# A change to a kernel

A Trainium2 kernel in raw Bass. Each change is traced through the code before it is run; then its result is given, and at the end why.

## The inputs

From the reference program:

~~~python
kernel_name = 'mk_macaron_d1_jaxref_r4_1d248c'
_drawn_inputs = setup_inputs
def setup_inputs(seed: int=0):
    np.random.seed(seed)
    _w = jnp.asarray
    def _L0_attn_setup():
        import jax, jax.numpy as jnp
        import numpy as np
        import math
        B, S, D = (4, 512, 256)
        H = 16
        HD = D // H
        DL = 64
        LAMBDA_DECAY = 0.01
        key = jax.random.key(seed)
        ks = jax.random.split(key, 8)
        sc = lambda fan_in: 1.0 / math.sqrt(fan_in)
        return {'x': jax.random.normal(ks[0], (B, S, D), dtype=jnp.float32), 'W_q': jax.random.normal(ks[1], (D, D), dtype=jnp.float32) * sc(D), 'W_k': jax.random.normal(ks[2], (D, D), dtype=jnp.float32) * sc(D), 'W_v': jax.random.normal(ks[3], (D, D), dtype=jnp.float32) * sc(D), 'W_o': jax.random.normal(ks[4], (D, D), dtype=jnp.float32) * sc(D), 'W_down_kv': jax.random.normal(ks[5], (D, DL), dtype=jnp.float32) * sc(D), 'W_up_k': jax.random.normal(ks[6], (DL, D), dtype=jnp.float32) * sc(DL), 'W_up_v': jax.random.normal(ks[7], (DL, D), dtype=jnp.float32) * sc(DL)}
    _L0_attn_in = _L0_attn_setup()
    def _L0_ffn_setup():
        import jax, jax.numpy as jnp
        import numpy as np
        EMBED = 256
        NUM_EXPERTS = 8
        TOP_K = 2
        key = jax.random.key(seed)
        ks = jax.random.split(key, 6)
        scale = EMBED ** (-0.5)
        return {'x': jax.random.normal(ks[0], (4, 1024, EMBED), jnp.float32), 'router_w': jax.random.normal(ks[1], (EMBED, NUM_EXPERTS), jnp.float32) * scale, 'router_b': jnp.zeros((NUM_EXPERTS,), jnp.float32), 'we_gate': jax.random.normal(ks[2], (NUM_EXPERTS, EMBED, EMBED), jnp.float32) * scale, 'we_up': jax.random.normal(ks[3], (NUM_EXPERTS, EMBED, EMBED), jnp.float32) * scale, 'we_down': jax.random.normal(ks[4], (NUM_EXPERTS, EMBED, EMBED), jnp.float32) * scale}
    _L0_ffn_in = _L0_ffn_setup()
    _d = {'L0_attn_x': _L0_attn_in['x'], 'L0_attn_W_q': _L0_attn_in['W_q'], 'L0_attn_W_k': _L0_attn_in['W_k'], 'L0_attn_W_v': _L0_attn_in['W_v'], 'L0_attn_W_o': _L0_attn_in['W_o'], 'L0_attn_W_down_kv': _L0_attn_in['W_down_kv'], 'L0_attn_W_up_k': _L0_attn_in['W_up_k'], 'L0_attn_W_up_v': _L0_attn_in['W_up_v'], 'L0_ffn_router_w': _L0_ffn_in['router_w'], 'L0_ffn_router_b': _L0_ffn_in['router_b'], 'L0_ffn_we_gate': _L0_ffn_in['we_gate'], 'L0_ffn_we_up': _L0_ffn_in['we_up'], 'L0_ffn_we_down': _L0_ffn_in['we_down']}
    _x0 = _d['L0_attn_x']
    _d['L0_attn_x'] = jax.random.normal(jax.random.fold_in(jax.random.key(seed), 1), (16, 1024, 256), dtype=_x0.dtype)
    del _x0
    return _d
def setup_inputs(seed=0):
    import zlib
    import numpy as np
    out = dict(_drawn_inputs(seed))
    spreads = {'L0_ffn_router_b': (0.0, 0.1)}
    factors = {}
    for name, (base, spread) in spreads.items():
        noise = np.random.default_rng([zlib.crc32(name.encode()), seed]).standard_normal(out[name].shape)
        drawn = base * np.exp(spread * noise) if base else spread * noise
        out[name] = jnp.asarray(drawn.astype(out[name].dtype))
    for name, factor in factors.items():
        out[name] = (out[name] * factor).astype(out[name].dtype)
    return out
~~~

## The kernel

This version passes the check below. Parts that the changes do not touch are left out, as marked.

~~~python
import concourse.bass as bass
from concourse import mybir
from contextlib import ExitStack
import numpy as np
F32 = mybir.dt.float32
BF16 = mybir.dt.bfloat16
F32R = mybir.dt.float32r
I32 = mybir.dt.int32
U32 = mybir.dt.uint32
ACT = mybir.ActivationFunctionType
ALU = mybir.AluOpType
AX = mybir.AxisListType
D = 256
S = 1024
# ... lines 15 to 18 left out
B = 16
# ... lines 20 to 26 left out
        self.engine, self.met = engine, {}
    def wait_ge(self, sem, n):
        if n > self.met.get(id(sem), 0):
            self.met[id(sem)] = n
            self.engine.wait_ge(sem, n)
class Signal:
    def __init__(self, sem, base):
        self.sem, self.base = sem, base
    def at(self, n):
        return self.sem, (self.base + n if n > 0 else 0)
class Signals:
    def __init__(self, nc, ctx):
        self.nc, self.ctx, self.sems, self.value = nc, ctx, {}, {}
    def new(self, name, total):
        if name not in self.sems:
            self.sems[name] = self.ctx.enter_context(self.nc.semaphore(name))
            self.value[name] = 0
        s = Signal(self.sems[name], self.value[name])
        self.value[name] += total
        return s
    def ring(self, name, totals):
        return [self.new(f"{name}{i}", n) for i, n in enumerate(totals)]
    def ends(self):
        return [(self.sems[k], v) for k, v in self.value.items()]
class Steps:
    def __init__(self, sem):
        self.sem, self.n = sem, 0
    def end(self, instruction):
        instruction.then_inc(self.sem, 1)
        self.n += 1
        return self.sem, self.n
def fence(w, ends):
    for sem, n in ends:
# ... lines 60 to 62 left out
class Moe:
    XB, Z, NX, NYB, CBF = 8, 4, 8, 6, 3
    def __init__(self, nc, sig, NT, xin, out, xs, ys, cst, w, begin, tag, tables=None, cuts=()):
# ... lines 66 to 76 left out
        NG, NB, Z, XB, NX, NYB, CBF = self.NG, self.NB, self.Z, self.XB, self.NX, self.NYB, self.CBF
        ctx = ExitStack()
        def sb(name, shape, dt=F32):
            return ctx.enter_context(nc.sbuf_tensor(tag + name, shape, dt))
# ... lines 81 to 84 left out
        self.ident = sb("ident", [128, 128])
# ... lines 86 to 91 left out
        self.P, self.EX, self.M = sb("P", [128, NT, 2]), sb("EX", [128, NT, 2]), sb("M", [128, NT, 2])
        self.X = sb("X", [128, XB, 4, D])
        self.xT = sb("xT", [128, Z, 2, 512])
        self.st, self.mv = sb("st", [128, Z, 4, 6]), sb("mv", [128, Z, 4, 2])
        self.ve, self.sq, self.rs = sb("ve", [128, Z, 4]), sb("sq", [128, Z, 4]), sb("rs", [128, Z, 4])
# ... lines 97 to 122 left out
        self.x_in = sig.ring("m_x_in", [16 * n for n in shares_of(NG, XB)])
# ... lines 124 to 129 left out
        self.var, self.root, self.normed = (sig.new("m_" + n, NG) for n in ("var", "root", "normed"))
# ... lines 131 to 135 left out
        self.rows, self.gate_diff, self.gate_exp, self.gates = (
            sig.new("m_" + n, 1) for n in ("rows", "gate_diff", "gate_exp", "gates"))
# ... lines 138 to 165 left out
    def sync(self, e, w):
        XB, NG, NX, NYB, NB = self.XB, self.NG, self.NX, self.NYB, self.NB
        fence(w, self.begin)
        for dst, src in ((self.ident[:], self.cst["ident"]), (self.trif[:], self.cst["tri"]),
                         (self.misc[:], self.cst["misc"]), (self.jf[:], self.cst["jf"]),
                         (self.rw[:], self.wt["rw"].rearrange("(k p) n -> p k n", p=128)),
                         (self.rb[:], self.wt["rb"].rearrange("(o n) -> o n", o=1).to_broadcast([128, E]))):
# ... lines 173 to 229 left out
        if not self.tables:
            late = range(self.cuts[-2], NG)
            for q in range(len(late) + 2):
                combine(late, q)
    def tensor(self, e, w, bank):
        NG, NB, Z = self.NG, self.NB, self.Z
# ... lines 236 to 309 left out
    def scalar(self, e, w, bank):
        NG, NB, Z = self.NG, self.NB, self.Z
# ... lines 312 to 347 left out
    def vector(self, e, w, bank, own):
# ... lines 349 to 359 left out
        for g in range(NG + 4):
# ... lines 361 to 404 left out
            if 0 <= (i := g - 1) < NG:
                z, xb = i % Z, i % self.XB
                sq, rs, ve = self.sq[:, z, :], self.rs[:, z, :], self.ve[:, z, :]
# ... lines 408 to 479 left out
        def add(groups, q):
# ... lines 481 to 513 left out
        if not self.tables:
            late = range(self.cuts[-2], NG)
            for q in range(len(late) + 2):
                add(late, q)
    def split_weight(self, e, w, i):
        dst = self.shares[i][1]
        w.wait_ge(*self.w_hi.at(i + 1))
        e.tensor_tensor(dst[1], self.wst[:, i % 2], dst[0].bitcast(F32), ALU.subtract).then_inc(self.w_lo.sem, 1)
    def results(self, e, w, own):
        P, T1, G = self.P, self.T1, self.G
        for x in range(E):
            for p in range(self.NH):
                tt = slice(4 * self.cuts[p], 4 * self.cuts[p + 1])
# ... lines 527 to 539 left out
    def gpsimd(self, e, w):
        NG = self.NG
        fence(w, self.begin)
        for g in range(NG):
            xb = g % self.XB
            w.wait_ge(*self.placed.at(g + 1))
            for t in range(4):
                for k in range(2):
                    e.indirect_dma_start(self.xs, bass.IndirectOffsetOnAxis(ap=self.idx[:, xb, t, k:k + 1], axis=0),
                                         self.X[:, xb, t, :], None).then_inc(self.scattered[xb].sem, 16)
        def gather(groups, q, blocks):
            for g in self.stage(groups, q)[0]:
                z = g % self.CBF
                for i in range(self.NYB):
                    w.wait_ge(*self.y_out[i].at(16 * shares_of(blocks, self.NYB)[i]))
                w.wait_ge(*self.rows.at(1))
                w.wait_ge(*self.added.at(g - self.CBF + 1))
                for t in range(4):
                    for k in range(2):
                        e.indirect_dma_start(
                            self.Y[:, z, 2 * t + k, :], None, self.ys[0:128 * blocks, :],
                            bass.IndirectOffsetOnAxis(ap=self.yi[:, 4 * g + t, k:k + 1], axis=0)).then_inc(self.y_in[z].sem, 16)
        if not self.tables:
            for j in range(self.NB + 2):
                if (q := self.early_at(j)) is not None:
                    gather(range(self.cuts[1]), q, self.NB0)
            for q in self.early_rest():
                gather(range(self.cuts[1]), q, self.NB0)
            late = range(self.cuts[-2], NG)
# ... lines 569 to 575 stand in the diff
        self.parts, self.mdram, self.cst, self.w, self.begin = parts, mdram, cst, w, begin
        self.NPAIR = NPAIR = B * H // 2
        NS, NP = self.NS, self.NP
        ctx = ExitStack()
        def sb(name, shape, dt=F32):
            return ctx.enter_context(nc.sbuf_tensor("at_" + name, shape, dt))
        self.qst, self.kst = sb("qst", [128, NS, 2, S], F32R), sb("kst", [128, NS, 2, S], F32R)
        self.P, self.Sd = sb("P", [128, NP, 512]), sb("Sd", [128, 4, 8, 128])
# ... lines 584 to 590 stand in the diff
        self.res, self.ob = sb("res", [128, 2, 512]), sb("ob", [128, 2, 512])
        self.ident, self.Dm = sb("ident", [128, 128]), sb("Dm", [128, 128])
        self.decay = sb("decay", [128, 2, S])
        self.wq, self.wk, self.wo = sb("wq", [128, 2, D]), sb("wk", [128, 2, D]), sb("wo", [128, 2, D])
        self.wd, self.wuk, self.wuv = sb("wd", [128, 2, DL]), sb("wuk", [DL, D]), sb("wuv", [DL, D])
# ... lines 596 to 598 left out
        self.st, self.mv = sb("st", [128, 6]), sb("mv", [128, 8, 2])
        self.ve, self.sq, self.rs = sb("ve", [128, 8]), sb("sq", [128, 8]), sb("rs", [128, 8])
        self.mx, self.mab = sb("mx", [128, 2, 2, 56]), sb("mab", [128, 2, 16])
        self.m = sb("m", [128, 2, 16])
        self.mT, self.mp = sb("mT", [16, 2, 128]), sb("mp", [16, 2, 2, 128], F32R)
        self.yib, self.gab = sb("yib", [128, 8, 2], U32), sb("gab", [128, 8, 2])
        self.rows = self.xT[:].rearrange("p k (t d) -> p (k t) d", d=D)
        ctx.close()
        self.plan = list(self.order())
# ... lines 608 to 614 stand in the diff
        self.ones_set, self.v_ones, self.v_zero = (sig.new("a_" + n, 1) for n in ("ones_set", "v_ones", "v_zero"))
        self.w_ready = sig.new("a_w_ready", 2)
# ... lines 617 to 633 stand in the diff
                    return
                yield item
# ... lines 636 to 670 stand in the diff
        if b == 0:
            yield ("load", 0)
        for half in range(2):
            yield ("gather", b, half)
            yield from [None] * 10
# ... lines 676 to 702 left out
    def norm_order(self, p):
# ... lines 704 to 709 left out
        for ch in range(2):
            for k in range(2):
                yield from (None, ("oturn", b, ch, k))
            for t2 in range(2 * ch, 2 * ch + 2):
                yield from (None, ("out", b, t2), None, ("sum", b, t2))
                if t2 < 2:
                    yield ("res", b, t2 + 2)
    def number(self):
        self.unit = {}
        for item in self.plan:
# ... lines 720 to 727 stand in the diff
        return self.taken.at(self.unit[item] + 1)
# ... lines 729 to 735 stand in the diff
        runs = [(0, o, 128 * o + 128, 896 - 128 * o, 1), (896 - 128 * o, o + 1, 0, 128 * o + 128, 0)]
        out = []
        for col, t, key, n, side in runs:
            for c0 in (0, 512):
# ... lines 740 to 743 left out
    def turned_pieces(self, kb, qh):
        out = []
        for q0, n, side in ((0, 128 * kb, 0), (128 * kb + 128, 896 - 128 * kb, 1)):
            a, z = max(q0, 512 * qh), min(q0 + n, 512 * qh + 512)
            if z > a:
                out.append((a, z - a, side))
        return out
    def sync(self, e, w):
        NS, wt, cst = self.NS, self.w, self.cst
        fence(w, self.begin)
        def fold(a):
            return a.rearrange("(k p) n -> p k n", p=128)
        for dst, src in ((self.ident[:], cst["ident"]), (self.decay[:, 0], cst["decn"]), (self.decay[:, 1], cst["decp"]),
# ... lines 757 to 759 left out
            e.dma_start(dst, src).then_inc(self.loaded.sem, 16)
        for kind, *at in self.plan:
            if kind == "load":
                b = at[0]
                if b:
                    w.wait_ge(*self.full("turn", b - 1, 1, 1))
                    w.wait_ge(*self.added.at(2 * b))
                e.dma_start(self.XR[:], self.x0[b].rearrange("(t p) d -> p t d", p=128)).then_inc(self.x_in.sem, 16)
                e.dma_start(self.yib[:], self.tables[0][:, 8 * b:8 * b + 8, :]).then_inc(self.x_in.sem, 16)
                e.dma_start(self.gab[:], self.tables[1][:, 8 * b:8 * b + 8, :]).then_inc(self.x_in.sem, 16)
            if kind == "keep":
                b = at[0]
                w.wait_ge(*self.added.at(2 * b + 2))
                e.dma_start(self.x1[b].rearrange("(t p) d -> p t d", p=128), self.XR[:]).then_inc(self.x1_out.sem, 16)
            if kind == "send":
                b, i = at
                of, hf, ch = i // 4, i // 2 % 2, i % 2
                if b >= 2:
                    for s in range(NS):
                        w.wait_ge(*self.stacked[s].at(192 * len(range(s, 8 * (b - 1), NS))))
# ... lines 780 to 791 stand in the diff
                    for tile, of, part in ((self.kst, 1, (0, 1, 0)), (self.qst, 0, (0, 0, 1))):
                        for r, c in enumerate(part):
                            row = 64 * hh + 16 * r
                            e.dma_start(tile[row:row + 16, s].bitcast(F32), self.parts[b % 2, of, c, h]).then_inc(self.stacked[s].sem, 16)
            if kind == "msend":
# ... lines 797 to 799 left out
                e.dma_start(self.mdram[z], self.mp[:, z].bitcast(F32)).then_inc(self.m_out.sem, 16)
                w.wait_ge(*self.m_out.at(16 * (p + 1)))
                for hh in (1, 0):
                    for v in range(2):
                        e.dma_start(self.qst[64 * hh + 48:64 * hh + 50, s, v, :].bitcast(F32).rearrange("c (t q) -> c t q", q=128),
                                    self.mdram[z, 8 * hh:8 * hh + 8].rearrange("t c q -> c t q")).then_inc(self.m_rows[s].sem, 16)
            if kind == "res":
                b, t2 = at
                w.wait_ge(*self.x1_out.at(16 * (b + 1)))
# ... lines 809 to 816 left out
    def tensor(self, e, w, ps, bank):
        NS, NP, V = self.NS, self.NP, bank[7]
# ... lines 819 to 821 left out
        def scores(n, o, z):
            s, r = n // 2 % NS, 64 * (n % 2)
            w.wait_ge(*self.stacked[s].at(192 * (n // 2 // NS + 1)))
            w.wait_ge(*self.s_read.at(z - 1))
            ins = None
            for col, t, key, ln, side in self.score_pieces(o):
                if ins:
                    yield
# ... lines 830 to 848 stand in the diff
            if item in self.unit:
                a = self.unit[item]
                to = bank[4 + a % 3]
                w.wait_ge(*self.taken.at(a - 2))
            if kind == "weight" and at[0] < 2:
# ... lines 854 to 856 left out
                ins.then_inc(self.filled.sem, 1)
            if kind == "weight" and at[0] == 2:
# ... lines 859 to 863 left out
                ins.then_inc(self.filled.sem, 1)
            if kind == "turn":
                b, ch, k = at
                w.wait_ge(*self.normed.at(b + 1))
# ... lines 868 to 900 left out
            if kind == "norm":
# ... lines 902 to 905 left out
                ins.then_inc(self.filled.sem, 1)
            if kind == "oturn":
                b, ch, k = at
                w.wait_ge(*self.shared.at(8 * b + 8))
                for t in range(4):
                    ins = e.transpose(to[:, 128 * t:128 * t + 128], self.OT[:, 4 * ch + t, 128 * k:128 * k + 128], self.ident[:])
                ins.then_inc(self.filled.sem, 1)
            if kind == "out":
                b, t2 = at
                w.wait_ge(*self.result("oturn", b, t2 // 2, 1))
                for j in range(2):
                    t = 2 * (t2 % 2) + j
                    for k in range(2):
                        ins = e.matmul(to[:, D * j:D * j + D], self.OF[:, k, 128 * t:128 * t + 128], self.wo[:, k, :],
                                       start=(k == 0), stop=(k == 1))
# ... lines 921 to 936 stand in the diff
                w.wait_ge(*self.result("values", b, 3))
                w.wait_ge(*self.v_ones.at(1))
# ... lines 939 to 945 stand in the diff
                                 start=(kb == 0), stop=(kb == 7)).then_inc(self.weighed.sem, 1)
    def scalar(self, e, w, bank):
        NP = self.NP
        fence(w, self.begin)
        for item in self.plan:
            kind, *at = item
            if item in self.unit:
                a = self.unit[item]
                of = bank[4 + a % 3]
                w.wait_ge(*self.filled.at(a + 1))
            if kind == "weight" and at[0] < 2:
                e.activation(self.wT.rearrange("p (j i q) -> p j i q", j=2, i=2)[:, :, at[0], :],
                             of[:, 0:256].rearrange("p (j q) -> p j q", j=2), ACT.Copy).then_inc(self.taken.sem, 1)
            if kind == "weight" and at[0] == 2:
                e.activation(self.wkv[:], of[:, 0:128].rearrange("p (k n) -> p k n", k=2), ACT.Copy).then_inc(self.taken.sem, 1)
            if kind == "root":
                b = at[0]
                w.wait_ge(*self.var.at(b + 1))
                e.activation(self.sq[:], self.ve[:], ACT.Sqrt).then_inc(self.root.sem, 1)
            if kind == "turn":
                b, ch, k = at
                w.wait_ge(*self.added.at(2 * b + 2))
                if b:
                    w.wait_ge(*self.full("values", b - 1, 3))
                e.activation(self.xT[:, k, 512 * ch:512 * ch + 512], of, ACT.Copy).then_inc(self.taken.sem, 1)
            if kind == "latent":
                b, ch = at
                e.activation(self.lat[:, 512 * ch:512 * ch + 512], of[0:DL, :], ACT.Copy).then_inc(self.taken.sem, 1)
            if kind == "project":
                b, i = at
                w.wait_ge(*self.scaled.at(8 * b + i))
                e.activation(self.qr[:], of, ACT.Copy).then_inc(self.taken.sem, 1)
# ... lines 978 to 985 stand in the diff
                    w.wait_ge(*self.weighed.at(256 * (b - 1)))
                e.activation(self.V[:, b % 2, 2 * t2:2 * t2 + 2, :, 0:16], of.rearrange("p (t h d) -> p t h d", t=2, h=H), ACT.Copy).then_inc(self.taken.sem, 1)
            if kind == "mturn":
                p = at[0]
                w.wait_ge(*self.m_out.at(16 * (p - 1)))
                e.activation(self.mp[:, p % 2, 0, :], of[0:16, 0:128], ACT.Copy, scale=-1.0)
                e.activation(self.mT[:, p % 2, :], of[0:16, 0:128], ACT.Copy, scale=-1.0).then_inc(self.taken.sem, 1)
            if kind == "norm":
                p = at[0]
                w.wait_ge(*self.shared.at(p - 1))
                e.activation(self.On[:, p % 2], of, ACT.Copy).then_inc(self.taken.sem, 1)
            if kind == "oturn":
                b, ch, k = at
                if ch or b:
                    w.wait_ge(*self.full("out", b if ch else b - 1, 1 if ch else 3))
                e.activation(self.OF[:, k, :], of, ACT.Copy).then_inc(self.taken.sem, 1)
            if kind == "out":
                b, t2 = at
# ... lines 1004 to 1014 stand in the diff
                w.wait_ge(*(self.full("norm", p - 2) if p >= 2 else self.result("weight", 2)))
                e.activation(self.Ou[:, p % 2], bank[7], ACT.Copy).then_inc(self.ou_copied.sem, 1)
    def vector(self, e, w, ps, bank, own):
        XR, sq, rs, ve, mv = self.XR, self.sq, self.rs, self.ve, self.mv
        fence(w, self.begin)
        for r in (32, 96):
            ins = e.memset(self.kst[r:r + 32, :, :, :].bitcast(F32), 1.0)
        ins.then_inc(self.ones_set.sem, 1)
        e.memset(self.V[:, :, :, :, 16:17], 1.0).then_inc(self.v_ones.sem, 1)
        e.memset(bank[7], 0.0).then_inc(self.v_zero.sem, 1)
        w.wait_ge(*self.loaded.at(176))
        e.tensor_tensor(self.wk[:], self.wk[:], self.wv, ALU.add).then_inc(self.w_ready.sem, 1)
# ... lines 1027 to 1045 stand in the diff
                if t:
                    w.wait_ge(*last)
                k = own.end(e.bn_stats(self.st[:], XR[:, t, :]))
                w.wait_ge(*k)
                last = own.end(e.bn_aggr(mv[:, t, :], self.st[:]))
            if kind == "var":
                w.wait_ge(*last)
                e.tensor_scalar_add(ve[:], mv[:, :, 1], EPS).then_inc(self.var.sem, 1)
            if kind == "newton":
                b = at[0]
                w.wait_ge(*self.root.at(b + 1))
                k = own.end(e.reciprocal(rs[:], sq[:]))
                w.wait_ge(*k)
                k = own.end(e.tensor_tensor(sq[:], rs[:], rs[:], ALU.mult))
                w.wait_ge(*k)
                k = own.end(e.tensor_tensor(sq[:], sq[:], ve[:], ALU.mult))
# ... lines 1062 to 1093 stand in the diff
                w.wait_ge(*last_fold)
                k = own.end(e.tensor_reduce(self.mab[:, 0, :], self.mx[:, p % 2].rearrange("p h (t k) -> p (h t) k", k=7), op=ALU.max, axis=AX.X))
                w.wait_ge(*k)
                w.wait_ge(*self.shifted.at(2 * (p - 1)))
                if p >= 2:
                    w.wait_ge(*self.full("mturn", p - 2))
# ... lines 1100 to 1118 stand in the diff
        for kind, *at in self.plan:
            if kind == "gather":
                b, half = at
                w.wait_ge(*self.x_in.at(48 * (b + 1)))
                w.wait_ge(*self.added.at(2 * b + half))
                if b:
                    w.wait_ge(*self.full("values", b - 1, 3))
                for t in range(4):
# ... lines 1127 to 1132 stand in the diff
                w.wait_ge(*self.result("project", b, i))
                w.wait_ge(*self.q_lo.at(8 * b + i))
                e.tensor_tensor(qs[:], self.qr[:].rearrange("p (o t) -> p o t", o=1).to_broadcast([128, 2, 512]),
                                self.decay[:, :, 512 * ch:512 * ch + 512], ALU.mult).then_inc(self.scaled.sem, 1)
# ... lines 1137 to 1143 stand in the diff
                w.wait_ge(*self.m_max.at(p + 1))
                sd = self.Sd[:, n % 4]
                e.tensor_tensor(sd, sd, self.m[:, p % 2, 8 * hh:8 * hh + 8].rearrange("p (t o) -> p t o", o=1).to_broadcast([128, 8, 128]),
                                ALU.subtract).then_inc(self.shifted.sem, 1)
            if kind == "mlo":
                p = at[0]
                w.wait_ge(*self.result("mturn", p))
                e.tensor_tensor(self.mp[:, p % 2, 1, :], self.mT[:, p % 2, :], self.mp[:, p % 2, 0, :].bitcast(F32), ALU.subtract).then_inc(self.m_parts.sem, 1)
            if kind == "sum":
                b, t2 = at
                w.wait_ge(*self.result("out", b, t2))
                w.wait_ge(*self.res_in[t2 % 2].at(16 * (2 * b + t2 // 2 + 1)))
                e.tensor_tensor(self.ob[:, t2 % 2], self.ob[:, t2 % 2], self.res[:, t2 % 2], ALU.add).then_inc(self.summed.sem, 1)
# ... lines 1157 to 1170 left out
def program(nc, a, cst, out):
    x, wq, wk, wv, wo, wdn, wuk, wuv, rw, rb, eg, eu, ed = a
    NT = B * S // 128
    with ExitStack() as ctx:
        ps = ctx.enter_context(nc.psum_tensor("psum", [128, 4096], F32))
        bank = [ps[:, 512 * i:512 * i + 512] for i in range(8)]
# ... lines 1177 to 1181 left out
        mdram = nc.dram_tensor("mdram", [2, 16, 2, 128], F32).ap()
        tables = [nc.dram_tensor(f"table{i}", [128, NT, 2], dt).ap() for i, dt in enumerate((U32, F32))]
        we = {"rw": rw, "rb": rb, "g": eg, "u": eu, "d": ed}
        wa = {"q": wq, "k": wk, "v": wv, "o": wo, "down": wdn, "upk": wuk, "upv": wuv}
        def flat(t):
# ... lines 1187 to 1192 stand in the diff
        block = ctx.enter_context(nc.Block())
        @block.sync
        def _(e):
            w = Waits(e)
# ... lines 1197 to 1214 left out
        def _(e):
            w = Waits(e)
            m1.tensor(e, w, bank)
            att.tensor(e, w, ps, bank)
            m2.tensor(e, w, bank)
        @block.gpsimd
# ... lines 1221 to 1227 stand in the diff
    from concourse.bass_utils import run_bass_kernel_spmd as _run
    nc = _bacc.Bacc("TRN2", target_bir_lowering=False, num_devices=1)
    arrays, args = {}, []
    for name in _INS:
        v = np.ascontiguousarray(inputs[name])
        arrays[f"in_{name}"] = v
        args.append(nc.dram_tensor(f"in_{name}", v.shape, mybir.dt.from_np(v.dtype), kind="ExternalInput").ap())
    cst = {}
    for name, v in consts().items():
        arrays[f"const_{name}"] = v
        cst[name] = nc.dram_tensor(f"const_{name}", v.shape, F32, kind="ExternalInput").ap()
# ... lines 1239 to 1242 left out
~~~

## The check

Each version is built for the chip and then run in the instruction-level simulator with its race detector on. The run must end, and the outputs must be finite and agree with the reference within bounds. A version can fail by a data race, a semaphore race, a deadlock, NaN or inf, wrong values, a read of memory that it has not written, or a refusal by the build. The simulator fills memory that was never written with NaN and refuses most reads of bytes that still belong to an earlier tile.

## Change 1, to the kernel above

~~~diff
--- before.py
+++ after.py
@@ -569,7 +569,7 @@
             for q in range(len(late) + 2):
                 gather(late, q, self.NB)
 class Attention:
-    NS, NP, LEAD, DIAG = 3, 8, 6, 7
+    NS, NP, LEAD, DIAG = 3, 8, 3, 7
     ORDER = (0, 1, 2, 7, 3, 4, 5, 6)
     def __init__(self, nc, sig, x0, ys, tables, x1, x2, parts, mdram, cst, w, begin):
         self.nc, self.x0, self.ys, self.tables, self.x1, self.x2 = nc, x0, ys, tables, x1, x2
@@ -584,7 +584,7 @@
         self.V = sb("V", [128, 2, 8, H, 17])
         self.XR, self.xT, self.lat = sb("XR", [128, 8, D]), sb("xT", [128, 2, S]), sb("lat", [DL, S])
         self.qr, self.qs = sb("qr", [128, 512]), sb("qs", [128, 2, 512])
-        self.hl = sb("hl", [128, 2, 2, 512], F32R)
+        self.hl = sb("hl", [128, 2, 2, 2, 512], F32R)
         self.OT, self.OF = sb("OT", [128, 8, D]), sb("OF", [128, 2, 512])
         self.Ou, self.On = sb("Ou", [128, 2, 512]), sb("On", [128, 2, 512])
         self.rc = sb("rc", [128, 4, 4])
@@ -608,7 +608,7 @@
         self.number()
         self.loaded, self.x_in = sig.new("a_loaded", 16 * 11), sig.new("a_x_in", 48 * B)
         self.y_in, self.x1_out = sig.new("a_y_in", 256 * B), sig.new("a_x1_out", 16 * B)
-        self.m_out, self.parts_out = sig.new("a_m_out", 16 * NPAIR), sig.new("a_parts_out", 32 * 8 * B)
+        self.m_out, self.parts_out = sig.new("a_m_out", 16 * NPAIR), sig.ring("a_parts_out", [32 * 4 * B] * 2)
         self.stacked = sig.ring("a_stacked", [192 * n for n in shares_of(NPAIR, NS)])
         self.m_rows = sig.ring("a_m_rows", [64 * n for n in shares_of(NPAIR, NS)])
         self.res_in, self.res_out = sig.ring("a_res_in", [32 * B] * 2), sig.ring("a_res_out", [32 * B] * 2)
@@ -617,17 +617,19 @@
         self.added, self.var, self.root, self.normed = (sig.new("a_" + n, B * k) for n, k in (("added", 2), ("var", 1), ("root", 1), ("normed", 1)))
         self.scaled, self.q_hi, self.q_lo = (sig.new("a_" + n, 8 * B) for n in ("scaled", "q_hi", "q_lo"))
         self.filled, self.taken = sig.new("a_filled", len(self.unit)), sig.new("a_taken", len(self.unit))
+        self.near = sig.new("a_near", 16 * NPAIR)
         self.s_filled, self.s_read = sig.new("a_s_filled", 16 * NPAIR), sig.new("a_s_read", 16 * NPAIR)
         self.shifted = sig.new("a_shifted", 2 * NPAIR)
         self.m_max, self.m_parts = sig.new("a_m_max", NPAIR), sig.new("a_m_parts", NPAIR)
         self.weighed, self.ou_copied, self.shared = sig.new("a_weighed", 32 * NPAIR), sig.new("a_ou_copied", NPAIR), sig.new("a_shared", NPAIR)
+        self.spread, self.inverse = sig.new("a_spread", B), sig.new("a_inverse", NPAIR)
         self.summed = sig.new("a_summed", 4 * B)
     def order(self):
         NPAIR, LEAD = self.NPAIR, self.LEAD
         yield from (("weight", 0), ("weight", 1), ("weight", 2))
         yield from (i for f in (self.gather_order, self.prep_order) for i in f(0) if i)
         ahead = [i for b in range(1, B) for i in ((b, self.gather_order(b)), (b, self.prep_order(b)))]
-        late, after, folding = [], [], 0
+        late, after = [], []
         def advance(queue):
             for item in queue[0][1]:
                 if item is None:
@@ -636,35 +638,36 @@
             queue.pop(0)
         for p in range(2):
             yield ("stack", p)
-        for s in range(-16 - LEAD, 16 * NPAIR + 4):
-            p, kb, half = s // 16, s % 16 // 2, s % 2
-            while after and after[0][0] <= s:
-                yield after.pop(0)[1]
-            if half and 0 < s - 1 <= 16 * NPAIR:
-                wp, wk = divmod((s - 1) // 2 - 1, 8)
+        for s in range(-8 - LEAD, 8 * NPAIR + 2):
+            p, kb = divmod(s, 8)
+            if kb == 0 and 2 <= p + 2 < NPAIR:
+                while ahead and ahead[0][0] <= (p + 2) // 8:
+                    yield from advance(ahead)
+                yield ("stack", p + 2)
+            z = s + 8 + LEAD
+            score = (z // 8, self.ORDER[z % 8]) if z < 8 * NPAIR else None
+            turn = (p, kb) if 0 <= s < 8 * NPAIR else None
+            if score or turn:
+                yield ("step", score, turn)
+            if score and score[1] == self.DIAG:
+                yield ("fold", score[0])
+            if score and z % 8 == 7:
+                yield ("max", score[0])
+                yield ("sub", 2 * score[0] + 1)
+            if 0 < s <= 8 * NPAIR:
+                wp, wk = divmod(s - 1, 8)
                 yield ("W", wp, wk)
                 if wk == 7:
                     late.append((wp, self.norm_order(wp)))
-            if s % 16 == 1 and 2 <= p + 2 < NPAIR:
-                while ahead and ahead[0][0] <= (p + 2) // 8:
-                    yield from advance(ahead)
-                yield ("stack", p + 2)
-            if late and (s % 2 == 0 or not ahead or s < 128 * (ahead[0][0] - 1)):
-                yield from advance(late)
-            elif ahead and s >= 128 * (ahead[0][0] - 1):
-                yield from advance(ahead)
-            z = s + 16 + LEAD
-            score = (2 * (z // 16) + z % 2, self.ORDER[z % 16 // 2]) if z < 16 * NPAIR else None
-            turn = (p, kb, 1 - half) if 0 <= s < 16 * NPAIR else None
-            if score or turn:
-                yield ("step", score, turn)
-            if folding:
-                yield ("fold", folding - 1)
-            folding = score[0] + 1 if score and score[1] == self.DIAG else 0
-            if score and z % 16 == 15:
-                yield ("max", z // 16)
-                yield ("sub", score[0])
-                after += [(s + 3, ("mturn", z // 16)), (s + 3, ("mlo", z // 16)), (s + 3, ("sub", score[0] - 1)), (s + 3, ("msend", z // 16))]
+            if after and after[0][0] <= s:
+                p_max = after.pop(0)[1]
+                yield from (("mturn", p_max), ("mlo", p_max), ("sub", 2 * p_max), ("msend", p_max))
+            if score and z % 8 == 7:
+                after.append((s + 1, score[0]))
+            for turn_of in ((late, ahead), (ahead, late)):
+                queue = next((q for q in turn_of if q and (q is late or s >= 64 * (q[0][0] - 1))), None)
+                if queue:
+                    yield from advance(queue)
         for _b, items in late:
             yield from (i for i in items if i)
     def gather_order(self, b):
@@ -720,8 +723,10 @@
             if item[0] in ("weight", "turn", "latent", "project", "values", "mturn", "norm", "oturn", "out"):
                 self.unit[item] = len(self.unit)
             if item[0] == "step" and item[2]:
-                for qh in range(2):
-                    self.unit["T", *item[2], qh] = len(self.unit)
+                p, kb = item[2]
+                for hh in (1, 0):
+                    for qh in (1 - kb // 4, kb // 4):
+                        self.unit["T", p, kb, hh, qh] = len(self.unit)
     def full(self, *item):
         return self.filled.at(self.unit[item] + 1)
     def result(self, *item):
@@ -729,7 +734,7 @@
     def ended(self, p):
         return self.full("T", p, 7, 0, 1) if p >= 0 else self.filled.at(0)
     def p_slot(self, p, kb, hh, qh):
-        return 32 * p + 4 * kb + 2 * (1 - hh) + qh
+        return 32 * p + 4 * kb + 2 * (1 - hh) + (qh ^ 1 - kb // 4)
     def score_pieces(self, o):
         if o == self.DIAG:
             return [(128 * t, t, 128 * t, 128, 0) for t in range(8)]
@@ -780,12 +785,13 @@
                 w.wait_ge(*self.q_lo.at(8 * b + i + 1))
                 for c in range(2):
                     dst = self.parts[b % 2, of, c, 8 * hf:8 * hf + 8].rearrange("h d v t -> (h d) v t")[:, :, 512 * ch:512 * ch + 512]
-                    e.dma_start(dst, self.hl[:, :, c, :].bitcast(F32)).then_inc(self.parts_out.sem, 16)
+                    e.dma_start(dst, self.hl[:, i % 2, :, c, :].bitcast(F32)).then_inc(self.parts_out[i % 2].sem, 16)
             if kind == "stack":
                 p = at[0]
                 b, s = p // 8, p % NS
                 w.wait_ge(*self.ones_set.at(1))
-                w.wait_ge(*self.parts_out.at(32 * 8 * (b + 1)))
+                for i in range(2):
+                    w.wait_ge(*self.parts_out[i].at(32 * 4 * (b + 1)))
                 w.wait_ge(*self.ended(p - NS))
                 for hh in range(2):
                     h = 2 * (p % 8) + hh
@@ -830,19 +836,28 @@
                 ins = e.matmul(ps[:, 1024 * (z % 2) + col:1024 * (z % 2) + col + ln], self.qst[r:r + 48, s, side, 128 * t:128 * t + 128],
                                self.kst[r:r + 48, s, 1 - side, key:key + ln], start=True, stop=True)
             ins.then_inc(self.s_filled.sem, 1)
+        def diagonal(p, kb, hh, r):
+            a, c = self.unit["T", p, kb, hh, kb // 4], 128 * (kb % 4)
+            return e.transpose(bank[4 + a % 3][:, c + r:c + r + 64], self.Sd[r:r + 64, (2 * p + hh) % 4, kb, :], self.ident[r:r + 64, r:r + 64])
         def turned(p, kb, hh):
-            s, r = p % NS, 64 * hh
+            s, r, d = p % NS, 64 * hh, kb // 4
+            far, near = (self.unit["T", p, kb, hh, qh] for qh in (1 - d, d))
             w.wait_ge(*self.m_rows[s].at(64 * (p // NS + 1)))
-            for qh in range(2):
-                a = self.unit["T", p, kb, hh, qh]
-                w.wait_ge(*self.taken.at(a - 2))
+            w.wait_ge(*self.taken.at(near - 2))
+            w.wait_ge(*self.shifted.at(2 * p + 2 - hh))
+            diagonal(p, kb, hh, r)
+            yield
+            for unit, qh in ((near, d), (far, 1 - d)):
                 runs = self.turned_pieces(kb, qh)
                 for q0, ln, side in runs:
-                    ins = e.matmul(bank[4 + a % 3][:, q0 - 512 * qh:q0 - 512 * qh + ln], self.kst[r:r + 50, s, side, 128 * kb:128 * kb + 128],
+                    ins = e.matmul(bank[4 + unit % 3][:, q0 - 512 * qh:q0 - 512 * qh + ln], self.kst[r:r + 50, s, side, 128 * kb:128 * kb + 128],
                                    self.qst[r:r + 50, s, 1 - side, q0:q0 + ln], start=True, stop=True)
                     if q0 == runs[-1][0]:
-                        ins.then_inc(self.filled.sem, 1)
+                        ins.then_inc(self.near.sem if unit == near else self.filled.sem, 1)
                     yield
+        def rest(p, kb, hh):
+            w.wait_ge(*self.near.at(16 * p + 2 * kb + 2 - hh))
+            diagonal(p, kb, hh, 64 - 64 * hh).then_inc(self.filled.sem, 1)
         z = 0
         for item in self.plan:
             kind, *at = item
@@ -921,16 +936,15 @@
                 ins.then_inc(self.filled.sem, 1)
             if kind == "step":
                 score, turn = at
+                for hh in range(2):
+                    work = ([scores(2 * score[0] + hh, score[1], z + hh)] if score else []) + ([turned(*turn, 1 - hh)] if turn else [])
+                    if turn and hh:
+                        rest(*turn, 1)
+                    while work:
+                        work = [g for g in work if next(g, 1) != 1]
                 if turn:
-                    p, kb, hh = turn
-                    a = self.unit["T", p, kb, hh, kb // 4]
-                    w.wait_ge(*self.shifted.at(2 * p + 2 - hh))
-                    w.wait_ge(*self.taken.at(a - 2))
-                    e.transpose(bank[4 + a % 3][:, 128 * (kb % 4):128 * (kb % 4) + 128], self.Sd[:, (2 * p + hh) % 4, kb, :], self.ident[:])
-                work = ([scores(*score, z)] if score else []) + ([turned(*turn)] if turn else [])
-                z += 1 if score else 0
-                while work:
-                    work = [g for g in work if next(g, 1) != 1]
+                    rest(*turn, 0)
+                z += 2 if score else 0
             if kind == "W":
                 p, kb = at
                 b = p // 8
@@ -939,7 +953,7 @@
                 w.wait_ge(*self.v_zero.at(1))
                 w.wait_ge(*self.ou_copied.at(p))
                 for hh in (1, 0):
-                    for qh in range(2):
+                    for qh in (1 - kb // 4, kb // 4):
                         w.wait_ge(*self.result("T", p, kb, hh, qh))
                         c = 32 * (2 * hh + qh)
                         e.matmul(V[c:c + 17, :], self.V[:, b % 2, kb, 2 * (p % 8) + hh, :], self.P[:, self.p_slot(p, kb, hh, qh) % NP, :],
@@ -978,8 +992,8 @@
             if kind == "hi":
                 j = 8 * at[0] + at[1]
                 w.wait_ge(*self.scaled.at(j + 1))
-                w.wait_ge(*self.parts_out.at(32 * j))
-                e.activation(self.hl[:, :, 0, :], self.qs[:], ACT.Copy).then_inc(self.q_hi.sem, 1)
+                w.wait_ge(*self.parts_out[j % 2].at(32 * (j // 2)))
+                e.activation(self.hl[:, j % 2, :, 0, :], self.qs[:], ACT.Copy).then_inc(self.q_hi.sem, 1)
             if kind == "values":
                 b, t2 = at
                 if b >= 2:
@@ -1004,11 +1018,13 @@
                 w.wait_ge(*self.res_out[t2 % 2].at(16 * (2 * b + t2 // 2)))
                 e.activation(self.ob[:, t2 % 2], of, ACT.Copy).then_inc(self.taken.sem, 1)
             if kind == "step" and at[1]:
-                for qh in range(2):
-                    i, a = self.p_slot(*at[1], qh), self.unit["T", *at[1], qh]
-                    w.wait_ge(*self.filled.at(a + 1))
-                    w.wait_ge(*self.weighed.at(i - NP + 1))
-                    e.activation(self.P[:, i % NP, :], bank[4 + a % 3], ACT.Exp).then_inc(self.taken.sem, 1)
+                p, kb = at[1]
+                for hh in (1, 0):
+                    for qh in (1 - kb // 4, kb // 4):
+                        i, a = self.p_slot(p, kb, hh, qh), self.unit["T", p, kb, hh, qh]
+                        w.wait_ge(*self.filled.at(a + 1))
+                        w.wait_ge(*self.weighed.at(i - NP + 1))
+                        e.activation(self.P[:, i % NP, :], bank[4 + a % 3], ACT.Exp).then_inc(self.taken.sem, 1)
             if kind == "W" and at[1] == 7:
                 p = at[0]
                 w.wait_ge(*self.weighed.at(32 * p + 32))
@@ -1027,19 +1043,6 @@
         e.tensor_scalar_mul(self.wq[:], self.wq[:], 1.0 / 16.0).then_inc(self.w_ready.sem, 1)
         last, z = None, 0
         for kind, *at in self.plan:
-            if kind == "add":
-                b, half, k = at
-                w.wait_ge(*self.x_in.at(48 * (b + 1)))
-                w.wait_ge(*self.y_in.at(128 * (2 * b + half + 1)))
-                if k:
-                    w.wait_ge(*last)
-                for t in range(4):
-                    tt = 4 * half + t
-                    ins = e.scalar_tensor_tensor(XR[:, tt, :], self.rows[:, 2 * t + k, :], self.gab[:, tt, k:k + 1], XR[:, tt, :], ALU.mult, ALU.add)
-                if k:
-                    ins.then_inc(self.added.sem, 1)
-                else:
-                    last = own.end(ins)
             if kind == "stats":
                 b, t = at
                 w.wait_ge(*self.added.at(2 * b + 2))
@@ -1062,32 +1065,26 @@
                 w.wait_ge(*k)
                 k = own.end(e.tensor_scalar(sq[:], sq[:], -0.5, 1.5, ALU.mult, ALU.add))
                 w.wait_ge(*k)
-                last = own.end(e.tensor_tensor(rs[:], rs[:], sq[:], ALU.mult))
-            if kind == "center":
-                b, t = at
-                w.wait_ge(*last)
-                w.wait_ge(*self.x1_out.at(16 * (b + 1)))
-                ins = e.tensor_scalar(XR[:, t, :], XR[:, t, :], mv[:, t, 0:1], rs[:, t:t + 1], ALU.subtract, ALU.mult)
-                if t == 7:
-                    ins.then_inc(self.normed.sem, 1)
+                e.tensor_tensor(rs[:], rs[:], sq[:], ALU.mult).then_inc(self.spread.sem, 1)
             if kind == "step" and at[0]:
-                n, o = at[0]
-                p, hh = n // 2, n % 2
-                of = ps[:, 1024 * (z % 2):1024 * (z % 2) + 1024].rearrange("p (b k) -> p b k", k=128)
-                w.wait_ge(*self.s_filled.at(z + 1))
-                if o == self.DIAG:
-                    if p >= 2:
-                        w.wait_ge(*self.full("T", p - 2, 7, hh, 1))
-                    e.tensor_tensor(self.Sd[:, n % 4], of, self.Dm[:].rearrange("p (o k) -> p o k", o=1).to_broadcast([128, 8, 128]),
-                                    ALU.mult).then_inc(self.s_read.sem, 1)
-                else:
-                    w.wait_ge(*self.m_max.at(p - 1))
-                    e.tensor_reduce(self.mx[:, p % 2, hh, 8 * o:8 * o + 8], of, op=ALU.max, axis=AX.X).then_inc(self.s_read.sem, 1)
-                z += 1
+                p, o = at[0]
+                for hh in range(2):
+                    of = ps[:, 1024 * hh:1024 * hh + 1024].rearrange("p (b k) -> p b k", k=128)
+                    w.wait_ge(*self.s_filled.at(z + hh + 1))
+                    if o == self.DIAG:
+                        if p >= 2:
+                            w.wait_ge(*self.full("T", p - 2, 7, hh, 1))
+                        e.tensor_tensor(self.Sd[:, (2 * p + hh) % 4], of, self.Dm[:].rearrange("p (o k) -> p o k", o=1).to_broadcast([128, 8, 128]),
+                                        ALU.mult).then_inc(self.s_read.sem, 1)
+                    else:
+                        w.wait_ge(*self.m_max.at(p - 1))
+                        e.tensor_reduce(self.mx[:, p % 2, hh, 8 * o:8 * o + 8], of, op=ALU.max, axis=AX.X).then_inc(self.s_read.sem, 1)
+                z += 2
             if kind == "fold":
-                n = at[0]
-                w.wait_ge(*self.s_read.at(16 * (n // 2) + 2 * self.ORDER.index(self.DIAG) + n % 2 + 1))
-                last_fold = own.end(e.tensor_reduce(self.mab[:, 1, 8 * (n % 2):8 * (n % 2) + 8], self.Sd[:, n % 4], op=ALU.max, axis=AX.X))
+                p = at[0]
+                w.wait_ge(*self.s_read.at(z))
+                for hh in range(2):
+                    last_fold = own.end(e.tensor_reduce(self.mab[:, 1, 8 * hh:8 * hh + 8], self.Sd[:, (2 * p + hh) % 4], op=ALU.max, axis=AX.X))
             if kind == "max":
                 p = at[0]
                 w.wait_ge(*self.s_read.at(z))
@@ -1100,19 +1097,10 @@
                 e.tensor_tensor(self.m[:, p % 2, :], self.mab[:, 0, :], self.mab[:, 1, :], ALU.max).then_inc(self.m_max.sem, 1)
             if kind == "share":
                 p = at[0]
-                on = self.On[:, p % 2].rearrange("p (t c x) -> p t c x", t=4, c=4)
                 w.wait_ge(*self.result("norm", p))
                 w.wait_ge(*self.shared.at(p))
-                k = own.end(e.reciprocal(self.rc[:], on[:, :, :, 16]))
-                w.wait_ge(*k)
-                if p >= 8:
-                    w.wait_ge(*self.full("oturn", p // 8 - 1, 1, 1))
-                for qh in range(2):
-                    ins = e.tensor_tensor(self.OT[:, 4 * qh:4 * qh + 4, 32 * (p % 8):32 * (p % 8) + 32].rearrange("p t (h x) -> p t h x", h=2),
-                                          on.rearrange("p t (h q) x -> p t h q x", q=2)[:, :, :, qh, 0:16],
-                                          self.rc[:].rearrange("p t (h q) -> p t h q", q=2)[:, :, :, qh:qh + 1].to_broadcast([128, 4, 2, 16]), ALU.mult)
-                ins.then_inc(self.shared.sem, 1)
-    def gpsimd(self, e, w):
+                e.reciprocal(self.rc[:], self.On[:, p % 2].rearrange("p (t c x) -> p t c x", t=4, c=4)[:, :, :, 16]).then_inc(self.inverse.sem, 1)
+    def gpsimd(self, e, w, own):
         fence(w, self.begin)
         qs, hl = self.qs, self.hl
         w.wait_ge(*self.loaded.at(176))
@@ -1127,6 +1115,36 @@
                     for k in range(2):
                         e.indirect_dma_start(self.rows[:, 2 * t + k, :], None, self.ys,
                                              bass.IndirectOffsetOnAxis(ap=self.yib[:, 4 * half + t, k:k + 1], axis=0)).then_inc(self.y_in.sem, 16)
+            if kind == "add":
+                b, half, k = at
+                w.wait_ge(*self.y_in.at(128 * (2 * b + half + 1)))
+                y = self.rows.rearrange("p (t k) d -> p t k d", k=2)[:, :, k]
+                x = self.XR[:, 4 * half:4 * half + 4]
+                got = own.end(e.tensor_tensor(y, y, self.gab[:, 4 * half:4 * half + 4, k:k + 1].to_broadcast([128, 4, D]), ALU.mult))
+                w.wait_ge(*got)
+                ins = e.tensor_tensor(x, x, y, ALU.add)
+                if k:
+                    ins.then_inc(self.added.sem, 1)
+                else:
+                    w.wait_ge(*own.end(ins))
+            if kind == "center":
+                b, t = at
+                w.wait_ge(*self.spread.at(b + 1))
+                w.wait_ge(*self.x1_out.at(16 * (b + 1)))
+                ins = e.tensor_scalar(self.XR[:, t, :], self.XR[:, t, :], self.mv[:, t, 0:1], self.rs[:, t:t + 1], ALU.subtract, ALU.mult)
+                if t == 7:
+                    ins.then_inc(self.normed.sem, 1)
+            if kind == "share":
+                p = at[0]
+                on = self.On[:, p % 2].rearrange("p (t h q x) -> p t h q x", t=4, h=2, q=2)
+                w.wait_ge(*self.inverse.at(p + 1))
+                if p >= 8:
+                    w.wait_ge(*self.full("oturn", p // 8 - 1, 1, 1))
+                for qh in range(2):
+                    ins = e.tensor_tensor(self.OT[:, 4 * qh:4 * qh + 4, 32 * (p % 8):32 * (p % 8) + 32].rearrange("p t (h x) -> p t h x", h=2),
+                                          on[:, :, :, qh, 0:16], self.rc[:].rearrange("p t (h q) -> p t h q", q=2)[:, :, :, qh:qh + 1].to_broadcast([128, 4, 2, 16]),
+                                          ALU.mult)
+                ins.then_inc(self.shared.sem, 1)
             if kind == "scale":
                 b, i = at
                 ch = i % 2
@@ -1137,7 +1155,7 @@
             if kind == "lo":
                 j = 8 * at[0] + at[1]
                 w.wait_ge(*self.q_hi.at(j + 1))
-                e.tensor_tensor(hl[:, :, 1, :], qs[:], hl[:, :, 0, :].bitcast(F32), ALU.subtract).then_inc(self.q_lo.sem, 1)
+                e.tensor_tensor(hl[:, j % 2, :, 1, :], qs[:], hl[:, j % 2, :, 0, :].bitcast(F32), ALU.subtract).then_inc(self.q_lo.sem, 1)
             if kind == "sub":
                 n = at[0]
                 p, hh = n // 2, n % 2
@@ -1187,6 +1205,7 @@
             return t.rearrange("b s d -> (b s) d")
         sig = Signals(nc, ctx)
         own = Steps(ctx.enter_context(nc.semaphore("dve_steps")))
+        pool_own = Steps(ctx.enter_context(nc.semaphore("pool_steps")))
         m1 = Moe(nc, sig, NT, flat(x), None, xs, ys, cst, we, [], "m1", tables)
         att = Attention(nc, sig, x, ys[0:128 * 264, :], tables, x1, x2, parts, mdram, cst, wa, sig.ends())
         m2 = Moe(nc, sig, NT, flat(x2), flat(out), xs, ys, cst, we, sig.ends(), "m2", cuts=(22,))
@@ -1221,7 +1240,7 @@
         def _(e):
             w = Waits(e)
             m1.gpsimd(e, w)
-            att.gpsimd(e, w)
+            att.gpsimd(e, w, pool_own)
             m2.gpsimd(e, w)
 def kernel(**inputs):
     import concourse.bacc as _bacc
~~~

### Trace

1. Inventory, in diff order.
- `LEAD` goes from 6 to 3, now in whole steps. `hl` gains a parity dimension (8 to 16 KiB per partition).
- `parts_out` becomes two semaphores. `near`, `spread` and `inverse` are new.
- `order()` runs whole steps of both heads. `number()` and `p_slot` order units as hh 1, 0 and far, near.
- `send`, `stack`, `hi` and `lo` follow the parity.
- `diagonal`, `turned` and `rest` split the diagonal transpose into two 64-row halves. `W` and the exps take the far half first.
- DVE loses `add`, `center` and the multiply of `share`; GpSimd gains them with `pool_own`. DVE `step` and `fold` handle both heads.

2. Space. The printed Attention tensors, `hl` at 16 KiB included, come to roughly 189 KiB. Lines 596 to 598 are left out. The limit is about 208 KiB, so the growth is not a concern unless those lines are large.

3. Schedule. With `LEAD` 3, z = s + 11, so scores of pair p run at s = 8p-11 to 8p-4 and turns at 8p to 8p+7.
- `max` and `sub 2p+1` fall at 8p-4; `mturn`, `mlo`, `sub 2p` and `msend` at 8p-3, before the first turn.
- `stack p` falls at 8p-16. It waits `ended(p-3)`, filled at step 8p-17, and precedes scores at 8p-11.
- The last trip is s = 1025. `W` for s-1 = 1023 comes at s = 1024. The final `late` loop drains the rest.

4. Does any wait point to a later plan item?
- The `DIAG` product has index 3, so s = 8p-8. It waits `full("T", p-2, 7, hh, 1)` from step 8p-9, which is earlier. For kb 7, d = 1, so qh 1 is the near unit, filled only after both diagonal halves.
- Exp waits `weighed.at(i - NP + 1)`. Four slots per kb in a ring of 8 means `W` of kb-2, emitted at step s-1, earlier.
- `values` of b waits `weighed.at(256*(b-1))`. Its last `W` is emitted at s = 64(b-1), before that trip's `advance`, and `ahead` opens only then.
- `Ou` waits `full("norm", p-2)`. The longest printed tail is pair 7's, with 12 Nones from `oturn` and `out`; lines 704 to 709 are left out. Starting at s = 64 with at least one late advance per step, it ends near 78, and `norm` 8 precedes `W(10, 7)` at 88. Margin remains.

5. Unit order. For kb = 0, d = 0: units a, a+1, a+2, a+3 are (1, far), (1, near), (0, far), (0, near). `filled` rises in `turned` at the far runs, then in `rest` for the near unit; `rest(*turn, 1)` runs before head 0's `turned`. The increments come as a, a+1, a+2, a+3, and ScalarE takes them in the same order. `qh ^ 1 - kb // 4` parses as qh ^ (1 - d): far gives 0, near gives 1. That matches the order of `weighed` increments in `W`. kb = 4 and kb = 7 give the same order with far = 0.

6. Can the two diagonal halves, in different row tiles, meet in one PSUM bank? The Trainium skill's PSUM page warns that TensorE writes from different row tiles to one bank are not kept apart by hardware. For hh = 1 the first half uses rows 64-127, as do the near runs. `rest` then uses rows 0-63 into the same bank, but first waits `self.near.at(16 * p + 2 * kb + 2 - hh)`.
- For p = 0, kb = 0: head 1 waits 1, head 0 waits 2; one increment per head, 16 per pair.
- The increment rides on the last near matmul; `turned_pieces(kb, kb // 4)` is never empty (kb 0 gives 128..512, kb 3 gives 0..384, kb 7 gives 512..896). MATMULs complete in order, so the first half is done too. The near wait orders the tiles.
- On reuse of the bank, `taken.at(near - 2)` covers unit near-3, and the far bank's previous unit is older still. ScalarE reads near only after `rest` adds to `filled`.
- Scores use rows 0 with banks 0-1 and rows 64 with banks 2-3, as z is even at every step.

7. Shapes of the transpose. `Sd[r:r+64, slot, kb, :]` is 64 by 128, the identity block 64 by 64 at the same partitions, and the output 128 by 64 at column c + r. The two halves fill c to c+127, and the runs skip exactly those columns. For kb = 3 they fill 384..511. The full bank is written before exp. `shifted.at(2p + 2 - hh)` matches `sub 2p+1` going first.

8. `hl` parity. `hi` j = 2 waits `parts_out[0]` at 32: both DMAs of j = 0. j = 127 waits `parts_out[1]` at 32·63. `lo` writes after `q_hi`, so it inherits that wait. `stack` of batch b needs 128(b+1) on each; totals are 2048 each. Can two sends of one parity share counts in flight? The later send follows its own `hi`, which waited for the full earlier count.

9. `add` on GpSimd. Its `x_in` wait has gone, but `gather` on the same queue waits `x_in.at(48 * (b + 1))` earlier, covering `XR` and `gab`. `y_in` is 128 per half. The multiply is followed by a wait on `got`; the k = 0 sum is waited through `own.end`, the k = 1 sum raises `added`. The in-place `y` lies in `xT`; `gather` waits `added` and `turn` waits `added.at(2b+2)`, so no stale or early overwrite. The view is [128, 4, 256] and `gab` broadcasts to it.

10. `center`. `spread` comes after the whole chain of statistics, `var`, root and Newton, so `mv` and `rs` are complete. `x1_out` is still waited. May DVE overwrite `mv` for b+1 early? `stats` waits `added.at(2b+4)`, raised by a later GpSimd instruction whose cores have each finished `center`. The operands are SBUF, two fp32 per-partition scalars.

11. `share`. DVE writes `rc` after `shared.at(p)`; GpSimd waits `inverse.at(p+1)`, which also carries the wait on `norm`. ScalarE's next write of the same `On` half waits `shared.at(p-1)`, and `OT` keeps its `oturn` wait. The views are [128, 4, 2, 16].

12. DVE `fold`: z is already advanced, so `s_read.at(z)` means both `Sd` products have landed. It also shows the previous `max` is finished, so `mab` is free. `max` waits the second fold; the queue is FIFO, so the first is included. `sub` follows `m_max`, hence after the folds read `Sd`.

13. Weighing. No printed line gives a fault. The riskiest new access is the second diagonal half, written from another row tile into the near bank; the wait on `near` in `rest` closes it. What is left is lines not shown and the builder's treatment of a 64-row fp32 transpose, on which the Trainium skill states no prohibition. The forecast is a pass.

Verdict before the run: it passes the check (chance of passing: 83 in 100).

### Result

The version passed the check. It also gave the right result on a Trainium2 chip.

## Why change 1 passed

A near version failed with a data race:

~~~text
PsumBankConflict: PSUM bank conflict (core 0): PE WRITE(psum) and the earlier PE WRITE(psum) both use PSUM bank 6, partitions 0-31, and nothing orders them: the earlier instruction is PE instruction #5119 and engine PE is only synchronized with PE instructions through #5112. PSUM collision: two Tensor Engine matmuls from different row tiles (stationary operands at SBUF partitions 64 and 0, tiling mode 64x128) write the same PSUM bank quadrant (partitions 0-127 and 0-127) without ordering. The PE array runs different row tiles of one tiling mode concurrently; on trn2 this is NRT error 1004 (PSUM_COLLISION) at 4 or more fp32 columns per matmul and silently wrong sums at 1-2 columns.
[cut]
~~~

From that version to this one:

~~~diff
--- before.py
+++ after.py
@@ -618,4 +618,5 @@
         self.scaled, self.q_hi, self.q_lo = (sig.new("a_" + n, 8 * B) for n in ("scaled", "q_hi", "q_lo"))
         self.filled, self.taken = sig.new("a_filled", len(self.unit)), sig.new("a_taken", len(self.unit))
+        self.near = sig.new("a_near", 16 * NPAIR)
         self.s_filled, self.s_read = sig.new("a_s_filled", 16 * NPAIR), sig.new("a_s_read", 16 * NPAIR)
         self.shifted = sig.new("a_shifted", 2 * NPAIR)
@@ -836,23 +837,26 @@
                                self.kst[r:r + 48, s, 1 - side, key:key + ln], start=True, stop=True)
             ins.then_inc(self.s_filled.sem, 1)
+        def diagonal(p, kb, hh, r):
+            a, c = self.unit["T", p, kb, hh, kb // 4], 128 * (kb % 4)
+            return e.transpose(bank[4 + a % 3][:, c + r:c + r + 64], self.Sd[r:r + 64, (2 * p + hh) % 4, kb, :], self.ident[r:r + 64, r:r + 64])
         def turned(p, kb, hh):
             s, r, d = p % NS, 64 * hh, kb // 4
             far, near = (self.unit["T", p, kb, hh, qh] for qh in (1 - d, d))
-            c = 128 * (kb % 4)
-            sd = self.Sd[:, (2 * p + hh) % 4, kb, :]
             w.wait_ge(*self.m_rows[s].at(64 * (p // NS + 1)))
             w.wait_ge(*self.taken.at(near - 2))
             w.wait_ge(*self.shifted.at(2 * p + 2 - hh))
-            e.transpose(bank[4 + near % 3][:, c + r:c + r + 64], sd[r:r + 64], self.ident[r:r + 64, r:r + 64])
+            diagonal(p, kb, hh, r)
             yield
             for unit, qh in ((near, d), (far, 1 - d)):
-                for q0, ln, side in self.turned_pieces(kb, qh):
+                runs = self.turned_pieces(kb, qh)
+                for q0, ln, side in runs:
                     ins = e.matmul(bank[4 + unit % 3][:, q0 - 512 * qh:q0 - 512 * qh + ln], self.kst[r:r + 50, s, side, 128 * kb:128 * kb + 128],
                                    self.qst[r:r + 50, s, 1 - side, q0:q0 + ln], start=True, stop=True)
-                    if unit == near:
-                        yield
-            ins.then_inc(self.filled.sem, 1)
-            o = 64 - r
-            e.transpose(bank[4 + near % 3][:, c + o:c + o + 64], sd[o:o + 64], self.ident[o:o + 64, o:o + 64]).then_inc(self.filled.sem, 1)
+                    if q0 == runs[-1][0]:
+                        ins.then_inc(self.near.sem if unit == near else self.filled.sem, 1)
+                    yield
+        def rest(p, kb, hh):
+            w.wait_ge(*self.near.at(16 * p + 2 * kb + 2 - hh))
+            diagonal(p, kb, hh, 64 - 64 * hh).then_inc(self.filled.sem, 1)
         z = 0
         for item in self.plan:
@@ -935,6 +939,10 @@
                 for hh in range(2):
                     work = ([scores(2 * score[0] + hh, score[1], z + hh)] if score else []) + ([turned(*turn, 1 - hh)] if turn else [])
+                    if turn and hh:
+                        rest(*turn, 1)
                     while work:
                         work = [g for g in work if next(g, 1) != 1]
+                if turn:
+                    rest(*turn, 0)
                 z += 2 if score else 0
             if kind == "W":
~~~

The weakest place is the near PSUM bank. The two 64-row halves of a diagonal transpose take their stationary operand from SBUF partitions 64 and 0, in different row tiles, yet write one bank across all 128 partitions. The Trainium skill's PSUM page gives the deciding rule: row tiles may not write one bank at the same time, and software must order them.

`rest` keeps it with `w.wait_ge(*self.near.at(16 * p + 2 * kb + 2 - hh))`. `near` is raised by the last near matmul, found by `q0 == runs[-1][0]`. Each (kb, head) adds one, 16 per pair, so head 1 of pair 0, kb 0 waits 1 and head 0 waits 2. By the skill, matmuls complete in order, so the first half and every near run are finished.

The near version issued the second transpose directly after the far runs, with no wait on TensorE's own completion. Its message reports bank 6, stationary operands at 64 and 0, mode 64x128, the earlier write being #5119 and PE synchronized only through #5112. It names no source line; the pair is likely a near-bank write by the first row tile and that second transpose. The differing lines add exactly that order, and the call to `rest` comes after the other work of the head. The near version on a chip: not run.

The trace in hindsight. The forecast was right. Step 6 decided it: it named the two row tiles in one bank, counted `near` as 1 and 2 for the first heads and 16 per pair, and closed on the wait in `rest`. Step 2's total and step 4's margin rest partly on left-out lines (596 to 598, and 704 to 709), and step 13 left the 64-row fp32 transpose open. The build and the right result on the chip settle that this form is accepted and computes correctly here.

To carry over. When one TensorE transpose is split into row halves that fill the same PSUM bank, find the semaphore wait or explicit drain on TensorE between the two row tiles, and for a wait check that its increment sits on the last matmul of the first tile into that bank or on a later matmul; issue order is not enough.
